# A change to a kernel

A Trainium2 kernel in raw Bass. Each change is traced through the code before it is run; then its result is given, and at the end why.

## The inputs

From the reference program:

~~~python
kernel_name = 'mk_conv_preact_d2_conv_nchw768_9aa759'
~~~

The reference program's inputs, by name, type and shape:

~~~text
x: float32 [2, 768, 64, 64]
L0_conv_in_proj_w: float32 [1536, 768]
L0_conv_conv_w: float32 [1536, 1, 3, 3]
L0_conv_conv_b: float32 [1536]
L0_conv_x_proj_w: float32 [56, 1536]
L0_conv_dt_w: float32 [1, 1536, 48]
L0_conv_dt_b: float32 [1, 1536]
L0_conv_A_log: float32 [1, 1536, 4]
L0_conv_D_param: float32 [1, 1536]
L0_conv_ln_g: float32 [1536]
L0_conv_ln_b: float32 [1536]
L0_conv_out_proj_w: float32 [768, 1536]
L1_conv_w1: float32 [2, 32, 24, 96]
L1_conv_b1: float32 [2, 32, 96]
L1_conv_w2: float32 [2, 32, 96, 24]
L1_conv_b2: float32 [2, 32, 24]
~~~

## The kernel

This version passes the check below. Parts that the changes do not touch are left out, as marked.

~~~python
from contextlib import ExitStack
import numpy as np
import concourse.bass as bass
from concourse import mybir
F32 = mybir.dt.float32
ALU = mybir.AluOpType
ACT = mybir.ActivationFunctionType
AX = mybir.AxisListType
P = 128
NB, C, H, W = 2, 768, 64, 64
L = H * W
DI = 2 * C
NS = 4
RANK = C // 16
KT = C // P
DT = DI // P
NP = DT // 2
ROWS = 4
T = ROWS * W
NCH = H // ROWS
TT = T // P
# ... lines 22 to 32 left out
SHARED = NP - 2
TAPS = [(1, 1), (0, 1), (2, 1), (1, 0), (1, 2), (0, 0), (0, 2), (2, 0), (2, 2)]
PE_TAPS = {SHARED: TAPS[:6], PE_PAIR: TAPS}
# ... lines 36 to 42 left out
def setup_stage(nc, d, k):
    with ExitStack() as ctx:
# ... lines 45 to 50 left out
        group = sb("setup_group", [P, KT, C])
        stats = sb("setup_stats", [P, L // 512, 6])
        agg = sb("setup_agg", [P, KT, NB, 2])
        moments = sb("setup_moments", [P, KT, NB, 2])
# ... lines 55 to 60 left out
        gmean = sb("setup_gmean", [P, KT * NB])
        gvar = sb("setup_gvar", [P, KT * NB])
        gsq = sb("setup_gsq", [P, KT * NB])
# ... lines 64 to 80 left out
        tiles = [(b, t) for b in range(NB) for t in range(KT)]
# ... lines 82 to 119 left out
        def _(dve):
# ... lines 121 to 139 left out
            dve.memset(k.one[:, :], 1.0)
# ... lines 141 to 157 left out
            link(dve.tensor_tensor(moments[:, :, :, 1], moments[:, :, :, 1], var, ALU.add))
# ... lines 159 to 168 left out
            both = ps_group[:, 0:KT * NB * 2].rearrange("p (t b m) -> p (t b) m", b=NB, m=2)
# ... lines 170 to 172 left out
            dve.tensor_scalar(gvar[:, :], gvar[:, :], 0.0, GN_EPS, ALU.max, ALU.add).then_inc(var_ok, 1)
# ... lines 174 to 180 left out
        def _(pe):
# ... lines 182 to 192 left out
            for c in range(KT):
                near = range(max(c - 1, 0), min(c + 2, KT))
# ... lines 195 to 198 left out
class Chunk:
    def __init__(self, c, b=None, i=None, odd=None):
# ... lines 201 to 204 left out
        fixed = isinstance(c, int)
        self.fixed = fixed
        self.there = not fixed or 1 <= c <= NB * NCH
        self.first = fixed and self.there and self.i == 0
        self.last = fixed and self.there and self.i == NCH - 1
        self.rows = ROWS - 1 if self.last else ROWS
    def __add__(self, n):
        if self.fixed:
# ... lines 213 to 224 left out
def scan_stage(nc, d, k):
    with ExitStack() as ctx:
# ... lines 227 to 238 left out
        xn = sb("xn", [P, KT, T])
        x0 = sb("x0", [P, KT, W])
# ... lines 241 to 251 left out
        xt = sb("xt", [P, TT, C])
        side = sb("side", [P, TT, C])
        row0 = sb("row0", [P, DT, W])
        ln = sb("ln", [P, 4, TT])
        ps_o = pb("ps_o", [P, TT, 2, 512])
        ps_i = pb("ps_i", [P, 512])
        ps_d = pb("ps_d", [P, 512])
        ps_x = pb("ps_x", [P, 512])
        ps_y = pb("ps_y", [P, 512])
# ... lines 261 to 265 left out
        conv_done, conv_taken = sem("conv_done"), sem("conv_taken")
        xp_done, xd_ready, bc_out, bc_in = sem("xp_done"), sem("xd_ready"), sem("bc_out"), [sem("b_in"), sem("c_in")]
# ... lines 268 to 272 left out
        ln_step, var_ready, log_ready, rstd_ready = sem("ln_step"), sem("var_ready"), sem("log_ready"), sem("rstd_ready")
        xb_ready, z_ready, zsq_ready, zst_done, zst_kept = sem("xb_ready"), sem("z_ready"), sem("zsq_ready"), sem("zst_done"), sem("zst_kept")
# ... lines 275 to 277 left out
        per_chunk = [
# ... lines 279 to 281 left out
            (y_ready, NP), (y_used, NP), (ysq_ready, NP), (tap_done, TAPPED), (conv_done, 2), (skip_ready, NP), (conv_taken, 1), (bc_out, 16), (bc_in[0], 16), (bc_in[1], 16),
            (z_ready, TT), (zsq_ready, TT), (zst_done, TT), (f1_done, TT), (f1_ready, TT),
            (ln_step, 3), (var_ready, 1), (log_ready, 1), (rstd_ready, 1), (zst_kept, 1),
            (x_normed, 1), (xp_done, 1), (xd_ready, 1), (xb_ready, 1),
# ... lines 286 to 289 left out
        xt_chunks = d.x_tok.rearrange("(g t p) c -> g p t c", t=TT, p=P)
        x2_chunks = d.x2.rearrange("(g t p) c -> g p t c", t=TT, p=P)
        z1_chunks = d.z1.rearrange("b q (i t h) c -> b i h q t c", t=TT, h=2)
        END = Chunk(NB * NCH)
        @block.sync
        def _(sp):
            def load_x(ch):
                if ch.c > 1 if ch.fixed else True:
# ... lines 298 to 302 left out
            def spread_bc(ch):
                sp.wait_ge(xd_ready, ch.c + 1)
                sp.sem_inc(turn, 1)
                for part in bc_in:
                    sp.wait_ge(part, 16 * ch.c)
                    sp.sem_inc(turn, 1)
                sp.dma_start(d.bc.rearrange("o (n t) -> (o n) t", t=T), k.xd[RANK:XR, :]).then_inc(bc_out, 16)
                sp.wait_ge(bc_out, 16 * (ch.c + 1))
                sp.sem_inc(turn, 1)
                for m, used in enumerate((dbu_ready, yc_done)):
                    sp.wait_ge(used, NP * ch.c)
                    sp.sem_inc(turn, 1)
                    sp.dma_start(bc[:, m, :, :].rearrange("p n t -> p (n t)"),
                                 d.bc[:, m * NS * T:(m + 1) * NS * T].to_broadcast([P, NS * T])).then_inc(bc_in[m], 16)
            def store(ch):
                sp.wait_ge(z_ready, TT * ch.c + TT)
                sp.sem_inc(turn, 1)
                sp.dma_start(x2_chunks[ch.c - 1], xt[:, :, :]).then_inc(x2_out, 16)
                sp.wait_ge(f1_ready, TT * ch.c + TT)
                sp.sem_inc(turn, 1)
                for h in range(2):
                    sp.dma_start(z1_chunks[ch.b, ch.i, h], side[h * W:(h + 1) * W, :, :]).then_inc(z1_out, 16)
            def body(ch):
                if (ch + 3).first:
                    sp.wait_ge(in0_done, NP)
                    load_x0((ch + 3).b)
                if (ch + -1).there:
                    store(ch + -1)
                sp.wait_ge(x2_out, 16 * ch.c)
                sp.sem_inc(turn, 1)
                sp.wait_ge(zsq_ready, TT * ch.c)
                sp.sem_inc(turn, 1)
                sp.wait_ge(f1_done, TT * ch.c)
                sp.sem_inc(turn, 1)
                sp.dma_start(xt[:, :, :], xt_chunks[ch.c - 1]).then_inc(xt_in, 16)
                if (ch + 1).there:
                    spread_bc(ch + 1)
                if (ch + 3).there:
                    load_x(ch + 3)
            load_x0(0)
            for c in range(1, 3):
                load_x(Chunk(c))
            spread_bc(Chunk(1))
            load_x(Chunk(3))
            chunk_loop(sp, body)
            store(END)
            sp.wait_ge(x2_out, 16 * (END.c + 1))
            sp.wait_ge(z1_out, 32 * (END.c + 1))
        @block.tensor
        def _(pe):
            def in_proj(ch, p):
                pe.wait_ge(xs_ready, NP * ch.c + p)
                if p == 0:
                    pe.wait_ge(x_normed, ch.c + 1)
                n = ch.rows * W
                for j in range(2):
                    m = (2 * p + j) * P
                    for t in range(KT):
                        last = pe.matmul(ps_i[:, j * T:j * T + n], k.w_in[:, t, m:m + P], xn[:, t, 0:n],
                                         start=(t == 0), stop=(t == KT - 1))
                last.then_inc(in_done, 1)
            def first_row(b, part):
                n = ROW_PARTS.index((b, part))
                pe.wait_ge(x0_normed, b + 1)
                if part.start:
                    pe.wait_ge(row0_ready, n)
                for j, m in enumerate(part):
                    for t in range(KT):
                        last = pe.matmul(ps_x[:, j * W:(j + 1) * W], k.w_in[:, t, m * P:(m + 1) * P], x0[:, t, :],
                                         start=(t == 0), stop=(t == KT - 1))
                last.then_inc(in0_done, 1)
            def convolve(ch, p):
                if p == SHARED:
                    pe.wait_ge(xd_ready, ch.c)
                    if ch.fixed and ch.c == 1:
                        pe.wait_ge(row0_ready, NP)
                else:
                    pe.wait_ge(centre_done, PE_PAIR * ch.c + PE_PAIR)
                pe.wait_ge(xs_ready, NP * ch.c + p + 1)
                if ch.first:
                    pe.wait_ge(xs_zero, 2 * NP * ch.b + p + 1)
                if ch.last:
                    pe.wait_ge(xs_zero, 2 * NP * ch.b + NP + p + 1)
                for j in range(2):
                    out = ps_x[:, j * T:(j + 1) * T].rearrange("p (r w) -> p r w", w=W)
                    for dy, dx in PE_TAPS[p]:
                        a, e = max(0, 1 - dx), W - max(0, dx - 1)
                        last = pe.matmul(out[:, :, a:e], k.conv_diag[:, DIAGS.index((p, j, (dy, dx))), :],
                                         xs[:, 2 * p + j, dy:dy + ROWS, a + dx - 1:e + dx - 1],
                                         start=((dy, dx) == TAPS[0]), stop=((dy, dx) == PE_TAPS[p][-1]), skip_group_check=True)
                last.then_inc(conv_done, 1)
# ... lines 394 to 401 stand in the diff
                for j in range(2):
                    t = 2 * p + j
                    last = pe.matmul(ps_x[0:XR, 0:T], k.w_x[:, t, :], u[:, ch.odd, t, :], start=(t == 0), stop=(t == DT - 1))
                if p == NP - 1:
                    last.then_inc(xp_done, 1)
            def step(ch, p):
                if p == 0:
                    pe.wait_ge(xd_ready, ch.c + 1)
                pe.wait_ge(delta_ready, NP * ch.c + p)
                for j in range(2):
                    m = (2 * p + j) * P
                    last = pe.matmul(ps_d[:, j * T:(j + 1) * T], k.w_dt[0:ONE + 1, m:m + P],
                                     k.xd[0:ONE + 1, :], start=True, stop=True)
                last.then_inc(dt_done, 1)
            def out_proj(ch, p, beside=None):
                pe.wait_ge(y_ready, NP * ch.c + p + 1)
# ... lines 418 to 423 stand in the diff
                    for tt in range(TT):
                        cut = slice(tt * P, (tt + 1) * P)
                        lhs = y[:, p % RING, j, cut]
                        pe.matmul(ps_o[:, tt, 0, 0:CH2 + 1], lhs, k.w_out[:, t, 0:CH2 + 1],
                                  start=(t == 0), stop=(t == DT - 1))
                        if beside is not None:
                            result_sums(beside, 2 * j + tt)
                        pe.matmul(ps_o[:, tt, 1, 0:CH2], lhs, k.w_out[:, t, CH2 + 1:C + 1],
                                  start=(t == 0), stop=(t == DT - 1))
                        last = pe.matmul(ps_y[:, tt:tt + 1], ysq[:, p % 2, j, cut], k.one[:, :],
                                         start=(t == 0 and tt == 0), stop=(t == DT - 1), skip_group_check=True)
                last.then_inc(y_used, 1)
            def transform(ch, tt):
                pe.wait_ge(z_ready, TT * ch.c + tt + 1)
                for j in range(2):
# ... lines 439 to 456 stand in the diff
                prev, nxt, far = ch + -1, ch + 1, ch + 2
                def project(p):
                    if far.there:
                        in_proj(far, p)
                if nxt.there:
                    convolve(nxt, SHARED)
                if prev.there:
                    out_proj(prev, NP - 1)
                step(ch, 2)
                project(0)
                project(1)
                step(ch, 3)
                if nxt.there:
                    convolve(nxt, PE_PAIR)
                if prev.there:
                    for tt in range(TT):
                        transform(prev, tt)
                project(2)
                step(ch, 4)
                out_proj(ch, 0)
                project(3)
# ... lines 478 to 484 stand in the diff
                if nxt.there:
                    for p in range(NP):
                        x_proj(nxt, p)
                out_proj(ch, 2)
                if nxt.there:
                    step(nxt, 0)
                project(5)
                if nxt.there:
                    step(nxt, 1)
                for p in (3, 4):
                    out_proj(ch, p)
            one, two = Chunk(1), Chunk(2)
            for p in range(NP):
                first_row(*ROW_PARTS[p])
                in_proj(one, p)
            for p in (SHARED, PE_PAIR):
                convolve(one, p)
            for p in range(3):
                in_proj(two, p)
            for p in range(NP):
                x_proj(one, p)
            step(one, 0)
            for p in range(3, NP):
                in_proj(two, p)
            step(one, 1)
            chunk_loop(pe, body)
            out_proj(END, NP - 1)
# ... lines 512 to 518 stand in the diff
                act.wait_ge(x_in, 16 * (ch.c + 1))
                for t in range(KT):
                    last = act.activation(xn[:, t, :], xn[:, t, :], ACT.Identity,
                                          bias=k.gn_shift[:, t, ch.b:ch.b + 1], scale=k.gn_scale[:, t, ch.b:ch.b + 1])
                last.then_inc(x_normed, 1)
            def norm_row(b):
                act.wait_ge(x0_in, 16 * (b + 1))
                for t in range(KT):
                    last = act.activation(x0[:, t, :], x0[:, t, :], ACT.Identity,
                                          bias=k.gn_shift[:, t, b:b + 1], scale=k.gn_scale[:, t, b:b + 1])
                last.then_inc(x0_normed, 1)
            def take_row(b, part):
                act.wait_ge(in0_done, ROW_PARTS.index((b, part)) + 1)
                act.activation(row0[:, part.start:part.stop, :], ps_x[:, 0:len(part) * W].rearrange("p (m w) -> p m w", w=W),
                               ACT.Copy).then_inc(row0_ready, 1)
            def take_xs(ch, p):
                a, e = 2 * p, 2 * p + 2
                if p == PE_PAIR:
                    act.wait_ge(conv_done, 2 * ch.c)
                else:
                    act.wait_ge(tap_done, TAPPED * (ch.c - 1) + TAP_END[p])
                if ch.first:
                    act.wait_ge(row0_ready, ROW_END[1] if ch.b else p + 1)
                    act.activation(xs[:, a:e, 1, :], row0[:, a:e, :], ACT.Copy).then_inc(xs_moved, 1)
                else:
                    act.activation(xs[:, a:e, 0:2, :], xs[:, a:e, ROWS:ROWS + 2, :], ACT.Copy).then_inc(xs_moved, 1)
                    act.wait_ge(xs_moved, NP * ch.c + p + 1)
                act.wait_ge(in_done, NP * ch.c + p + 1)
                act.activation(xs[:, a:e, 2:2 + ch.rows, :],
                               ps_i[:, :].rearrange("p (j r w) -> p j r w", j=2, w=W)[:, :, 0:ch.rows, :],
                               ACT.Copy).then_inc(xs_ready, 1)
            def centre(ch, p):
                if not ch.fixed or ch.c > 1:
                    act.wait_ge(y_ready, NP * (ch.c - 2) + p + 1)
                if p in PE_TAPS:
                    act.wait_ge(conv_done, 2 * ch.c + (p - SHARED + 1))
                else:
                    act.wait_ge(xs_ready, NP * ch.c + p + 1)
                for j in range(2):
                    t = 2 * p + j
                    if p in PE_TAPS:
                        last = act.activation(u[:, ch.odd, t, :], ps_x[:, j * T:(j + 1) * T], ACT.Identity, bias=k.conv_b[:, t:t + 1])
                    else:
                        last = act.activation(u[:, ch.odd, t, :], xs[:, t, 1:1 + ROWS, :], ACT.Identity,
                                              bias=k.conv_b[:, t:t + 1], scale=k.conv_w[:, t, 4:5])
                last.then_inc(conv_taken if p == PE_PAIR else centre_done, 1)
            def silu(ch):
                for p in range(NP):
                    if p == PE_PAIR:
                        act.wait_ge(conv_taken, ch.c + 1)
                    else:
                        act.wait_ge(tap_done, TAPPED * ch.c + TAP_END[p])
                    v = u[:, ch.odd, 2 * p:2 * p + 2, :]
                    act.activation(v, v, ACT.Silu).then_inc(u_ready, 1)
                act.preload_act_table_set("natural_log_exp_and_others")
            def take_xd(ch):
                act.wait_ge(xp_done, ch.c + 1)
                act.wait_ge(dt_done, NP * ch.c)
                act.wait_ge(bc_out, 16 * ch.c)
                act.activation(k.xd[0:XR, :], ps_x[0:XR, 0:T], ACT.Copy).then_inc(xd_ready, 1)
            def log_part(ch, p):
                n = NP * ch.c + p
                act.wait_ge(dt_done, n + 1)
                act.wait_ge(delta_ready, n)
                v = q[:, :, :].rearrange("p j n -> p (j n)")
                act.activation(v, ps_d[:, :], ACT.Abs).then_inc(abs_done, 1)
                act.wait_ge(abs_done, n + 1)
                act.activation(v, v, ACT.Exp, scale=-1.0).then_inc(exp_done, 1)
                act.wait_ge(exp_done, n + 1)
                act.activation(v, v, ACT.Ln, bias=1.0).then_inc(q_ready, 1)
            def decay(ch, p):
                act.wait_ge(delta_ready, NP * ch.c + p + 1)
                act.wait_ge(scan_done, NP * ch.c + p)
                for j in range(2):
                    for n in range(NS):
                        a = (2 * p + j) * NS + n
                        last = act.activation(da[:, j, n, 1:T + 1], delta[:, j, :], ACT.Exp, scale=k.a_neg[:, a:a + 1])
                last.then_inc(da_ready, 1)
            def times_d(ch, p):
                act.wait_ge(du_ready, NP * ch.c + p + 1)
                for j in range(2):
                    t = 2 * p + j
                    last = act.activation(u[:, ch.odd, t, :], u[:, ch.odd, t, :], ACT.Copy, scale=k.d_par[:, t:t + 1])
                last.then_inc(skip_ready, 1)
            def square(ch, p):
                act.wait_ge(y_ready, NP * ch.c + p + 1)
                act.wait_ge(y_used, NP * ch.c + p - 1)
                act.activation(ysq[:, p % 2, :, :], y[:, p % RING, :, :], ACT.Square).then_inc(ysq_ready, 1)
            def inverse_deviation(ch):
                act.wait_ge(var_ready, ch.c + 1)
                act.activation(ln[:, 3, :], ln[:, 2, :], ACT.Ln).then_inc(log_ready, 1)
                act.wait_ge(log_ready, ch.c + 1)
                act.activation(ln[:, 3, :], ln[:, 3, :], ACT.Exp, scale=-0.5).then_inc(rstd_ready, 1)
            def square_result(ch, tt):
                act.wait_ge(z_ready, TT * ch.c + tt + 1)
                act.wait_ge(z1_out, 32 * (ch.c + 1))
                act.activation(side[:, tt, :], xt[:, tt, :], ACT.Square).then_inc(zsq_ready, 1)
            def take_transform(ch, tt):
                act.wait_ge(f1_done, TT * ch.c + tt + 1)
                act.wait_ge(zst_done, TT * ch.c)
                act.activation(side[:, tt, :].rearrange("p (j c) -> p j c", j=2), ps_o[:, tt, :, 0:CH2],
                               ACT.Copy).then_inc(f1_ready, 1)
            def body(ch):
                prev, nxt, far = ch + -1, ch + 1, ch + 2
                if nxt.there:
                    take_xs(nxt, 5)
                if prev.there:
                    square(prev, 5)
                times_d(ch, 0)
                if far.there:
                    norm(far)
                act.preload_act_table_set("natural_log_exp_and_others")
                decay(ch, 1)
                log_part(ch, 2)
                if nxt.there:
                    centre(nxt, SHARED)
                for p in range(1, 4):
                    if far.there:
                        take_xs(far, p - 1)
                    if p == 1 and prev.there:
                        inverse_deviation(prev)
                    square(ch, p - 1)
                    times_d(ch, p)
                    if p == 2:
                        if nxt.there:
                            centre(nxt, PE_PAIR)
                        if prev.there:
                            for tt in range(TT):
                                take_transform(prev, tt)
                    if far.there:
                        centre(far, p - 1)
                    decay(ch, p + 1)
                    if p == 3 and prev.there:
                        for tt in range(TT):
                            square_result(prev, tt)
                    log_part(ch, p + 2)
                    if (ch + 3).first and p == 2:
                        norm_row((ch + 3).b)
                    if (ch + 3).first and p == 3:
                        for b, part in ROW_PARTS[NP:]:
                            take_row(b, part)
                if far.there:
                    take_xs(far, 3)
                square(ch, 3)
                times_d(ch, 4)
                if nxt.there:
                    silu(nxt)
                decay(ch, 5)
                if nxt.there:
                    take_xd(nxt)
                if far.there:
                    centre(far, 3)
                    take_xs(far, 4)
                if nxt.there:
                    log_part(nxt, 0)
                square(ch, 4)
                times_d(ch, 5)
                if nxt.there:
                    decay(nxt, 0)
                    log_part(nxt, 1)
            one, two = Chunk(1), Chunk(2)
            norm_row(0)
            norm(one)
            for p in range(NP):
                take_row(*ROW_PARTS[p])
                take_xs(one, p)
                if p < SHARED:
                    centre(one, p)
            norm(two)
            for p in (SHARED, PE_PAIR):
                centre(one, p)
            for p in range(2):
                take_xs(two, p)
                centre(two, p)
            silu(one)
            take_xd(one)
            log_part(one, 0)
            act.wait_ge(carry_zero, 1)
            decay(one, 0)
            for p in range(2, NP - 1):
                take_xs(two, p)
                if p < SHARED:
                    centre(two, p)
            log_part(one, 1)
            chunk_loop(act, body)
            square(END, 5)
            inverse_deviation(END)
            for tt in range(TT):
                take_transform(END, tt)
            for tt in range(TT):
                square_result(END, tt)
        @block.vector
        def _(dve):
            def convolve(ch, p):
                dve.wait_ge(centre_done, PE_PAIR * ch.c + p + 1)
                if ch.first:
                    dve.wait_ge(xs_zero, 2 * NP * ch.b + p + 1)
                if ch.last:
                    dve.wait_ge(xs_zero, 2 * NP * ch.b + NP + p + 1)
                base = TAPPED * ch.c + TAP_END[p] - 2 * len(DVE_TAPS[p])
                for n, (dy, dx) in enumerate(DVE_TAPS[p]):
                    for j in range(2):
                        t = 2 * p + j
                        if n:
                            dve.wait_ge(tap_done, base + 2 * n - 1 + j)
                        a, e = max(0, 1 - dx), W - max(0, dx - 1)
                        out = u[:, ch.odd, t, :].rearrange("p (r w) -> p r w", w=W)[:, :, a:e]
                        dve.scalar_tensor_tensor(out, xs[:, t, dy:dy + ROWS, a + dx - 1:e + dx - 1],
                                                 k.conv_w[:, t, 3 * dy + dx:3 * dy + dx + 1], out,
                                                 ALU.mult, ALU.add).then_inc(tap_done, 1)
            def softplus(ch, p):
                n = NP * ch.c + p
                dve.wait_ge(q_ready, n + 1)
                dve.wait_ge(da_ready, n)
                dve.scalar_tensor_tensor(delta[:, :, :].rearrange("p j n -> p (j n)"), ps_d[:, :], 0.0,
                                         q[:, :, :].rearrange("p j n -> p (j n)"), ALU.max, ALU.add).then_inc(delta_ready, 1)
            def times_u(ch, p):
                n = NP * ch.c + p
                dve.wait_ge(delta_ready, n + 1)
                dve.wait_ge(dbu_ready, n)
                dve.tensor_tensor(du[:, :, :], delta[:, :, :], u[:, ch.odd, 2 * p:2 * p + 2, :], ALU.mult).then_inc(du_ready, 1)
            def first_state(ch, p):
                dve.tensor_copy(st[:, :, :, 0], carry[:, 2 * p:2 * p + 2, :])
            def inflow(ch, p):
                n = NP * ch.c + p
                dve.wait_ge(sum_done, n)
                dve.wait_ge(du_ready, n + 1)
                dve.wait_ge(bc_in[0], 16 * (ch.c + 1))
                dve.tensor_tensor(st[:, :, :, 1:T + 1], du[:, :, None, :].to_broadcast([P, 2, NS, T]),
                                  bc[:, 0:1, :, :].to_broadcast([P, 2, NS, T]), ALU.mult).then_inc(dbu_ready, 1)
            def scan(ch, p):
                n = NP * ch.c + p
                dve.wait_ge(da_ready, n + 1)
                dve.wait_ge(dbu_ready, n + 1)
                states = st[:, :, :, :].rearrange("p j n t -> p (j n t)")
                dve.tensor_tensor_scan(states, da[:, :, :, :].rearrange("p j n t -> p (j n t)"), states, 0.0,
                                       ALU.mult, ALU.add).then_inc(scan_done, 1)
            def keep_state(ch, p):
                n = NP * ch.c + p
                dve.wait_ge(scan_done, n + 1)
                dve.tensor_copy(carry[:, 2 * p:2 * p + 2, :], st[:, :, :, T]).then_inc(carry_kept, 1)
            def times_c(ch, p):
                n = NP * ch.c + p
                dve.wait_ge(bc_in[1], 16 * (ch.c + 1))
                dve.wait_ge(carry_kept, n + 1)
                v = st[:, :, :, 1:T + 1]
                dve.tensor_tensor(v, v, bc[:, 1:2, :, :].to_broadcast([P, 2, NS, T]), ALU.mult).then_inc(yc_done, 1)
            def half_sum(ch, p):
                dve.wait_ge(yc_done, NP * ch.c + p + 1)
                dve.tensor_tensor(st[:, :, 0:2, 1:T + 1], st[:, :, 0:2, 1:T + 1], st[:, :, 2:4, 1:T + 1], ALU.add).then_inc(half_done, 1)
            def state_sum(ch, p):
                n = NP * ch.c + p
                dve.wait_ge(half_done, n + 1)
                dve.wait_ge(y_used, n + 1 - RING)
                dve.tensor_tensor(y[:, p % RING, :, :], st[:, :, 0, 1:T + 1], st[:, :, 1, 1:T + 1], ALU.add).then_inc(sum_done, 1)
            def skip(ch, p):
                n = NP * ch.c + p
                dve.wait_ge(sum_done, n + 1)
                dve.wait_ge(skip_ready, n + 1)
                v = y[:, p % RING, :, :]
                dve.tensor_tensor(v, v, u[:, ch.odd, 2 * p:2 * p + 2, :], ALU.add).then_inc(y_ready, 1)
            def layer_norm(ch):
                n = 3 * ch.c
                mean, sq, var = (ln[:, m, :] for m in range(3))
                dve.wait_ge(y_used, NP * ch.c + NP)
                dve.wait_ge(rstd_ready, ch.c)
                dve.tensor_scalar(mean, ps_o[:, :, 0, CH2], 1.0 / DI, None, ALU.mult).then_inc(ln_step, 1)
                dve.wait_ge(ln_step, n + 1)
                dve.tensor_tensor(sq, mean, mean, ALU.mult).then_inc(ln_step, 1)
                dve.wait_ge(ln_step, n + 2)
                dve.scalar_tensor_tensor(var, ps_y[:, 0:TT], 1.0 / DI, sq, ALU.mult, ALU.subtract).then_inc(ln_step, 1)
                dve.wait_ge(ln_step, n + 3)
                dve.tensor_scalar(var, var, 0.0, LN_EPS, ALU.max, ALU.add).then_inc(var_ready, 1)
            def result(ch):
                dve.wait_ge(rstd_ready, ch.c + 1)
                dve.wait_ge(xb_ready, ch.c + 1)
                for tt in range(TT):
                    tile = xt[:, tt, :].rearrange("p (j c) -> p j c", j=2)
                    dve.scalar_tensor_tensor(tile, ps_o[:, tt, :, 0:CH2], ln[:, 3, tt:tt + 1], tile,
                                             ALU.mult, ALU.add).then_inc(z_ready, 1)
# ... lines 799 to 805 stand in the diff
                    after, q_ = (ch, p + 1) if p + 1 < NP else (nxt, 0)
                    conv, r = (nxt, p + 2) if p + 2 < NP else (far, p + 2 - NP)
                    scan(ch, p)
# ... lines 809 to 816 stand in the diff
                    half_sum(ch, p)
                    if p == NP - 1 and ch.last and after.there:
                        dve.wait_ge(carry_kept, NP * ch.c + NP)
                        dve.memset(carry[:, :, :], 0.0).then_inc(carry_zero, 1)
                        dve.wait_ge(carry_zero, 2 + ch.b)
                    if after.there:
                        first_state(after, q_)
                    state_sum(ch, p)
                    if after.there:
                        inflow(after, q_)
                    skip(ch, p)
                    if p == 1 and prev.there:
                        result(prev)
                    if conv.there and r < PE_PAIR:
# ... lines 831 to 836 stand in the diff
            dve.memset(carry[:, :, :], 0.0).then_inc(carry_zero, 1)
            dve.wait_ge(carry_zero, 1)
            for p in range(PE_PAIR):
                convolve(one, p)
            for p in range(2):
                convolve(two, p)
            softplus(one, 0)
            times_u(one, 0)
            first_state(one, 0)
            inflow(one, 0)
            chunk_loop(dve, body)
            layer_norm(END)
            result(END)
            keep_sums(END)
        @block.gpsimd
        def _(pool):
            for s, n in per_chunk:
                pool.sem_inc(s, n)
            def edge(ch):
                for p in range(NP):
                    if ch.first:
                        if p == PE_PAIR:
                            pool.wait_ge(conv_done, 2 * ch.c)
                        else:
                            pool.wait_ge(tap_done, TAPPED * (ch.c - 1) + TAP_END[p])
                        pool.memset(xs[:, 2 * p:2 * p + 2, 0, :], 0.0).then_inc(xs_zero, 1)
                    if ch.last:
                        pool.wait_ge(xs_moved, NP * ch.c + p + 1)
                        pool.memset(xs[:, 2 * p:2 * p + 2, ROWS + 1, :], 0.0).then_inc(xs_zero, 1)
            def body(ch):
                if (ch + 2).there:
                    edge(ch + 2)
                pool.wait_ge(xt_in, 16 * (ch.c + 1))
                for tt in range(TT):
                    last = pool.tensor_tensor(xt[:, tt, :], xt[:, tt, :], k.bv[:, :], ALU.add)
                last.then_inc(xb_ready, 1)
            edge(Chunk(1))
            chunk_loop(pool, body)
def mlp_stage(nc, d, k):
    with ExitStack() as ctx:
        def sb(name, shape):
            return ctx.enter_context(nc.sbuf_tensor(name, shape, F32))
        def pb(name, shape):
            return ctx.enter_context(nc.psum_tensor(name, shape, F32))
        def sem(name):
            return ctx.enter_context(nc.semaphore(name))
        PAD = 16
        NPOS = KW * H
        QC = C // 4
        UNITS = 16
        zt = sb("zt", [P, 2, KW, C + PAD])
        zt0 = sb("zt0", [P, C + PAD])
        w1 = sb("mlp_w1", [P, BP, HM * P])
        w2 = sb("mlp_w2", [P, BP, HM, 2 * PC])
        b1 = sb("mlp_b1", [P, BP, HM])
        b2 = sb("mlp_b2", [P, BP, 2 * PC])
        f_h = sb("f_h", [P, 3, 2, H])
        i_h = sb("i_h", [P, P])
        spec = sb("spec", [P, 2, NPOS])
        hid = sb("hid", [P, 2, HM, NPOS])
        val = sb("val", [P, 2, KW // 2, 2 * PC])
        clip = sb("clip", [P, 2, KW // 2, 2 * PC])
        shr = sb("shr", [P, KW // 2, 2, C])
        inv = sb("inv", [P, KW, C])
        cols = sb("cols", [P, KW, C])
        member = sb("member", [P, KT, NG])
        ones = sb("mlp_ones", [H, P])
        gm = sb("gm", [P, NB, NG])
        gv = sb("gv", [P, NB, NG])
# ... lines 906 to 933 left out
        def images(engine, step, end=None):
# ... lines 935 to 945 left out
        def _(sp):
# ... lines 947 to 957 left out
            def store(b, n, t, quarter):
                part = slice(quarter * QC, (quarter + 1) * QC)
                hold(cols_ready, UNITS * (n + 2) + UNITS // 4 * (quarter + 1))
                if t < NST:
                    for r in range(2):
                        sp.dma_start(z2_cols[b, r, :, t * KW:(t + 1) * KW, part],
                                     cols[r * H:(r + 1) * H, :, part]).then_inc(z2_out[quarter], 16)
                else:
                    hold(z2_out[quarter], 32 * (n + 2))
                    sp.dma_start(d.z2[b, :, 0:2, part], cols[0:H, 0:2, part]).then_inc(z2_out[quarter], 32)
            def step(b, n, t):
# ... lines 969 to 974 left out
                for quarter in range(4):
# ... lines 976 to 979 left out
                    part = slice(quarter * QC, (quarter + 1) * QC)
                    for f in range(2):
                        for r in range(2):
                            sp.dma_start(inv[r * H:(r + 1) * H, f:m:2, part],
                                         shr[f * H:(f + 1) * H, 0:m // 2, r, part]).then_inc(inv_in[quarter], 16)
# ... lines 985 to 1000 left out
        def _(pe):
            pe.wait_ge(table_in, 16 * 3)
            for b in range(NB):
                for t in range(KT):
                    pe.matmul(ps_c[:, b * NG:(b + 1) * NG], k.sums[:, b, t:t + 1].to_broadcast([P, P]),
                              member[:, t, :], start=(t == 0), stop=(t == KT - 1))
# ... lines 1007 to 1033 left out
            def second(n, a, width):
# ... lines 1035 to 1037 left out
                for f in range(width // 2):
                    for t in (1, 0, 2):
# ... lines 1040 to 1042 left out
                        last = pe.matmul(out, hid[:, a % 2, t, f * P:(f + 1) * P], w,
                                         start=(t == 1), stop=(t != 1), skip_group_check=True)
# ... lines 1045 to 1107 left out
        def _(dve):
# ... lines 1109 to 1116 left out
            for b in range(NB):
                for j in range(2):
                    per_channel = (ps_h[:, 2 * b + j, 0:CH2] if b * 2 + j < HM else ps_v[:, 0, 0:CH2]).rearrange("p (g c) -> p g c", c=GC)
                    last = dve.tensor_reduce(gm[:, b, j * BP:(j + 1) * BP], per_channel, AX.X, ALU.add)
# ... lines 1121 to 1127 left out
            dve.tensor_scalar(gt[:, :, :], gv[:, :, :], 0.0, GN_EPS, ALU.max, ALU.add).then_inc(var_ok, 1)
# ... lines 1129 to 1132 left out
            for table, out in ((gv, scale), (gm, shift)):
                pairs = table[:, :, :].rearrange("p b (a e) -> p b a e", e=2)
                link(dve.tensor_scalar(pick[:, :, :], pairs[:, :, :, 0], k.mask[:, 0:1], None, ALU.mult))
                for b in range(NB):
                    last = dve.scalar_tensor_tensor(out[:, b, :], pairs[:, b, :, 1], k.mask[:, 1:2], pick[:, b, :],
                                                    ALU.mult, ALU.add)
# ... lines 1139 to 1145 left out
            def take_spec(n, a, buf, width):
# ... lines 1147 to 1150 left out
                if buf is None:
                    dve.wait_ge(spec_ready, BP * (n + 2) + a + 1)
                    dve.tensor_scalar(spec[0:H, a % 2, 0:1], spec[0:H, a % 2, 0:1], now[0:H, 1, a:a + 1], None,
                                      ALU.add).then_inc(dc_done, 1)
            def relu(n, a, width):
# ... lines 1156 to 1158 left out
                dve.tensor_scalar(hid[:, a % 2, t, 0:width * H], ps_h[:, t, 0:width * H], b1[:, a, t:t + 1], 0.0,
                                  ALU.add, ALU.max).then_inc(hid_dve, 1)
            def shrink(n, a, width):
# ... lines 1162 to 1165 left out
                dve.tensor_tensor(v, ps_v[:, a % 2, 0:m * 2 * PC].rearrange("p (f c) -> p f c", f=m),
                                  b2[:, a:a + 1, :].to_broadcast([P, m, 2 * PC]), ALU.add).then_inc(val_ready, 1)
# ... lines 1168 to 1190 left out
def last_stage(nc, d, k):
    with ExitStack() as ctx:
# ... lines 1193 to 1245 left out
        def _(dve):
            with dve.Fori(0, N // 2) as i:
                for e in range(2):
# ... lines 1249 to 1251 left out
                    for t in range(U):
                        dve.wait_ge(back, U * (m + 2) + t + 1)
                        dve.tensor_tensor(o[:, e, t, :].rearrange("p (j c) -> p j c", j=2), ps[:, e, t, :, 0:CH2],
                                          x[:, e, t, :].rearrange("p (j c) -> p j c", j=2), ALU.add).then_inc(summed, 1)
# ... lines 1256 to 1264 left out
def build(nc, d):
    with ExitStack() as kept:
# ... lines 1267 to 1269 left out
        k.sums = keep(kept, "sums", [P, NB, KT])
        k.mask = keep(kept, "mask", [P, 2])
        with ExitStack() as first:
            k.w_in = keep(first, "w_in", [P, KT, DI])
            k.w_out = keep(first, "w_out", [P, DT, C + 1])
            k.one = keep(first, "one", [P, 1])
# ... lines 1276 to 1282 left out
            k.gn_scale = keep(first, "gn_scale", [P, KT, NB])
            k.gn_shift = keep(first, "gn_shift", [P, KT, NB])
# ... lines 1285 to 1291 left out
def constants():
# ... lines 1293 to 1314 left out
    tables = dict(
        f_w=np.kron(two, f) * norm, i_w=np.kron(two, i) * norm, f_h=f_h * norm, i_h=i_h * norm,
        group=group.reshape(KT, P, C).transpose(1, 0, 2), member=member.reshape(KT, P, NG).transpose(1, 0, 2),
# ... lines 1318 to 1376 left out
~~~

## The check

Each version is built for the chip and then run in the instruction-level simulator with its race detector on. The run must end, and the outputs must be finite and agree with the reference within bounds. A version can fail by a data race, a semaphore race, a deadlock, NaN or inf, wrong values, a read of memory that it has not written, or a refusal by the build. The simulator fills memory that was never written with NaN and refuses most reads of bytes that still belong to an earlier tile.

## Change 1, to the kernel above

~~~diff
--- before.py
+++ after.py
@@ -394,8 +394,6 @@
             def x_proj(ch, p):
                 if p == 0:
                     pe.wait_ge(conv_taken, ch.c + 1)
-                    if not ch.fixed or ch.c > 1:
-                        pe.wait_ge(zst_kept, ch.c - 1)
                     if (ch + 2).first:
                         pe.wait_ge(row0_ready, ROW_END[(ch + 2).b])
                 pe.wait_ge(u_ready, NP * ch.c + p + 1)
@@ -418,6 +416,8 @@
                 if p == 0:
                     pe.wait_ge(f1_ready, TT * ch.c)
                     pe.wait_ge(var_ready, ch.c)
+                    if not ch.fixed or ch.c > 1:
+                        pe.wait_ge(zst_kept, ch.c - 1)
                 pe.wait_ge(ysq_ready, NP * ch.c + p + 1)
                 for j in range(2):
                     t = 2 * p + j
@@ -439,18 +439,13 @@
                     last = pe.matmul(ps_o[:, tt, j, 0:CH2], k.f_w[:, :], xt[:, tt, j * CH2:(j + 1) * CH2],
                                      start=True, stop=True)
                 last.then_inc(f1_done, 1)
-            def result_sums(ch, part):
-                if part == 0:
-                    if (ch + 2).there:
-                        pe.wait_ge(conv_taken, ch.c + 3)
-                    else:
-                        pe.wait_ge(xd_ready, END.c + 1)
+            def result_sums(ch, part, alone=False):
                 tt, half = part // 2, part % 2
                 if half == 0:
                     pe.wait_ge(zsq_ready, TT * ch.c + tt + 1)
                 for t in range(half * KT // 2, (half + 1) * KT // 2):
-                    last = pe.matmul(ps_x[:, t:t + 1], side[:, tt, t * P:(t + 1) * P], k.one[:, :],
-                                     start=(part == 0 and t == 0), stop=(tt == TT - 1), skip_group_check=True)
+                    last = pe.matmul(ps_y[:, TT + t:TT + t + 1], side[:, tt, t * P:(t + 1) * P], k.one[:, :],
+                                     start=(alone and part == 0 and t == 0), stop=(tt == TT - 1), skip_group_check=True)
                 if half:
                     last.then_inc(zst_done, 1)
             def body(ch):
@@ -478,7 +473,7 @@
                 step(ch, 5)
                 out_proj(ch, 1, beside=prev if prev.there else None)
                 if (ch + 3).first:
-                    pe.wait_ge(zst_kept, ch.c)
+                    pe.wait_ge(conv_taken, nxt.c + 1)
                     for b, part in ROW_PARTS[NP:]:
                         first_row(b, part)
                 project(4)
@@ -512,7 +507,9 @@
             for tt in range(TT):
                 transform(END, tt)
             for part in range(4):
-                result_sums(END, part)
+                if part == 0:
+                    pe.wait_ge(var_ready, END.c + 1)
+                result_sums(END, part, alone=True)
         @block.scalar
         def _(act):
             def norm(ch):
@@ -799,7 +796,7 @@
             def keep_sums(ch):
                 dve.wait_ge(zst_done, TT * ch.c + TT)
                 dve.wait_ge(zst_kept, ch.c)
-                dve.tensor_tensor(k.sums[:, ch.b, :], k.sums[:, ch.b, :], ps_x[:, 0:KT], ALU.add).then_inc(zst_kept, 1)
+                dve.tensor_tensor(k.sums[:, ch.b, :], k.sums[:, ch.b, :], ps_y[:, TT:TT + KT], ALU.add).then_inc(zst_kept, 1)
             def body(ch):
                 prev, nxt, far = ch + -1, ch + 1, ch + 2
                 for p in range(NP):
@@ -809,8 +806,6 @@
                     if after.there:
                         softplus(after, q_)
                     keep_state(ch, p)
-                    if p == 4 and prev.there:
-                        keep_sums(prev)
                     times_c(ch, p)
                     if after.there:
                         times_u(after, q_)
@@ -831,6 +826,8 @@
                         convolve(conv, r)
                     if p == 0 and prev.there:
                         layer_norm(prev)
+                    if p == 4 and prev.there:
+                        keep_sums(prev)
             one, two = Chunk(1), Chunk(2)
             dve.memset(da[:, :, :, 0], 0.0)
             dve.memset(k.sums[:, :, :], 0.0)
~~~

### Trace

1. Hunks in order.
- H1, `x_proj` (PE): drops `wait_ge(zst_kept, ch.c - 1)` before writes to `ps_x`.
- H2, `out_proj` (PE): adds that wait at `p == 0`; touches `ps_o`, `ps_y`.
- H3, `result_sums` (PE): drops the `conv_taken` and `xd_ready` waits; output moves from `ps_x[:, t]` to `ps_y[:, TT + t]`; `start` only when `alone`.
- H4, PE body: before `first_row`, `zst_kept >= ch.c` becomes `conv_taken >= nxt.c + 1`.
- H5, PE tail: adds `var_ready >= END.c + 1`, passes `alone=True`.
- H6, `keep_sums` (DVE): reads `ps_y[:, TT:TT + KT]`.
- H7, H8, DVE body: `keep_sums(prev)` moves to the end of trip `p == 4`.

2. Numbers. KT = 6, DT = 12, NP = 6, T = 256, TT = 2, END.c = 32. `per_chunk` gives every listed semaphore one chunk's worth at the start, so the step for chunk c brings a count-1 semaphore to c + 1. `keep_sums(c)` gives `zst_kept` = c + 1, `layer_norm(c)` gives `var_ready` = c + 1. `ps_y` is 512 fp32, one bank. Columns 0..1 hold the y sums, columns 2..7 now hold the z sums; all in bounds. PE writing PSUM and DVE reading one PSUM input are legal. No space is added.

3. Accumulation bits. Does `result_sums` with `start` false add onto old data? The Trainium skill, page "PSUM — Partial Sum Buffer", states that a first matmul clears the written-bits of the whole bank over the quadrants it writes, and that a later matmul without the flag overwrites where the bit is clear. `out_proj(c, 0)` has `start=(t == 0 and tt == 0)` on `ps_y[:, 0:1]`, with 128 output partitions. In `out_proj(c, 1, beside=prev)` the parts run as `2 * j + tt` = 0, 1, 2, 3. Parts 0 and 1 (tt 0) overwrite columns 2..4 and 5..7, parts 2 and 3 (tt 1) add. The values of the sums are right at that moment. In the tail, `alone` sets `start` on part 0, t 0, after `var_ready >= 33` shows `layer_norm(32)` has read columns 0..1. Closed.

4. Bank sharing of `ps_y`. PE writes to this bank in `out_proj(c, p)` for p = 0..4 of body c, and for p = 5 at the head of body c + 1. DVE now reads it twice per body: `layer_norm(prev)` and `keep_sums(prev)`. The same page warns that two engines on one bank and quadrant at once collide even at disjoint columns, so each read must be ordered against every PE write to the bank. `layer_norm(prev)` is covered on both sides: `y_used >= NP * ch.c + NP` before it, `var_ready >= ch.c` in `out_proj(c, 0)` after it.

5. `keep_sums(c - 1)` in DVE body c, against earlier writes. Take c = 2. The DVE order in trip p = 4 is `scan(2, 4)`, ..., `state_sum(2, 4)`, `inflow(2, 5)`, `skip(2, 4)`, possibly a convolve, then `keep_sums(1)`. Its waits are `zst_done >= 4`, met inside `out_proj(2, 1)`, and `zst_kept >= 1`. `state_sum(2, 4)` waits `y_used >= n + 1 - RING` with n = 16, that is 17 - RING. `y_used` reaches 12 + p + 1 when `out_proj(2, p)` ends, so this covers p = 4 - RING at most. The definition of RING is left out; even RING = 1 covers only `out_proj(2, 3)`.

6. The same read against `out_proj(2, 4)`. That call waits `y_ready >= 17`, incremented by `skip(2, 4)`, and `ysq_ready >= 17`, from `square(2, 4)`, which waits `y_ready >= 17` and `y_used >= 15`. Does either pass through `keep_sums(1)`? `skip(2, 4)` precedes it on DVE. The ACT steps ahead of `square(2, 4)` include `decay(2, 5)` (`delta_ready >= 18`, `scan_done >= 17`, both from trip 4 before `skip`), `take_xd(3)` and `log_part(3, 0)` (`delta_ready >= 18`), `centre(4, 3)` (`y_ready >= 16`) and `take_xs(4, 4)` (`tap_done` for chunk 3, SHARED pair). In trip 4 the DVE convolve is `(far, 0)`; pair 4 of chunk 3 was convolved in trip 2. None of these is incremented at or after `keep_sums(1)`. In the other direction `keep_sums(1)` waits for no `y_used` of 17. So the matmul `ps_y[:, tt:tt + 1]` of `out_proj(2, 4)` and the DVE read of `ps_y[:, 2:8]` are ordered neither way, in one bank on all four quadrants. With RING >= 2 `out_proj(2, 3)` is in question too.

7. Does H2 close it? `out_proj(c, 0)` waits `zst_kept >= c - 1`, which `keep_sums(c - 2)` supplies. For c = 2 this is 1, met by the starting value; for c = 3 it is 2, from `keep_sums(1)`. It orders the next body's clearing matmul and overwrite after the read, which `y_ready` from `skip(3, 0)` follows as well. It sits under `p == 0` only and does nothing for p = 4 of body 2. The gap repeats at c = 17 (`y_ready >= 107`) and c = 32. It first arises in body 2, since `prev.there` is false for c = 1. `out_proj(2, 5)` waits on `skip(2, 5)`, issued after `keep_sums(1)`.

8. H1. `ps_x` no longer holds the sums, so DVE does not read it. `x_proj` keeps `conv_taken >= ch.c + 1`, which covers ACT's last `centre` read. No hazard on `ps_x` goes with the removed wait.

9. H3's removed waits and H4. `conv_taken >= ch.c + 3` in the old code is a constant as printed for the `ps_x` use; the sums no longer touch `ps_x`. `first_row` writes `ps_x` after `convolve(nxt, PE_PAIR)`, and the new `conv_taken >= nxt.c + 1` is incremented by `centre(nxt, PE_PAIR)`, the read of that data. ACT issues it at p = 2, before `take_row` at p = 3, and it needs only `conv_done`, which PE gave earlier. No cycle forms.

10. Deadlock from H7/H8 and H5. `keep_sums(1)` waits on `out_proj(2, 1)`, which needs `zsq_ready` from `square_result(1, tt)` at ACT p = 3; ACT reaches that after `decay(2, 4)`, which needs DVE trip 3 only. The read now stands later than before, and its only PE waiter is in the next body. In the tail, `keep_sums(31)` precedes `layer_norm(32)` on DVE, `var_ready` reaches 33, and `keep_sums(32)` waits `zst_done >= 66` with no PE write after it.

11. Weighing. Values are right by step 3, and no wait hangs. The one fault is the unordered pair of step 6: a DVE read of bank `ps_y` against PE writes to other columns of that bank, structurally unordered from body 2 onward. The columns are disjoint, so detection depends on the check working per bank, which its list of failures includes. The forecast is a data race reported as a PSUM bank conflict on `ps_y`.

Verdict before the run: it fails with a data race (chance of passing: 22 in 100).

### Result

The version failed with a data race.

~~~text
PsumBankConflict: PSUM bank conflict (core 0): PE WRITE(ps_y) and the earlier DVE READ(ps_y) both use PSUM bank 7, partitions 0-31, and nothing orders them: the earlier instruction is DVE instruction #551 and engine PE is only synchronized with DVE instructions through #524.
Prior Instruction I-8530 : DVE TensorTensor wait:S[zst_kept]>=R[DVE_tmp_8230] out=[dt.float32@sums_set:[[12, 128], [1, 6]]] in=[dt.float32@sums_set:[[12, 128], [1, 6]], dt.float32@ps_y_set+2:[[512, 128], [1, 6]]] op=AluOpType.add  update:S[zst_kept]++1
Current Instruction I-1813 :  PE Matmult out=[dt.float32@ps_y_set:[[512, 128], [1, 1]]] in=[dt.float32@one_set:[[1, 128], [1, 1]], dt.float32@ysq_set:[[1024, 128], [1, 128]]] start_tensor_calc=False stop_tensor_calc=False tile_size=(128, 128) tile_position=(0, 0) 
~~~

## Trying a fix

Step 6 found this: DVE #551 is `keep_sums` reading `ps_y` from column 2, and PE, synchronized through #524, writes column 0 in bank 7, as `out_proj(ch, 4)` does. The read needs `out_proj(ch, 4)` behind it and `out_proj(ch, 5)` ahead, hence trip 5 before `skip`.

~~~diff
--- before.py
+++ after.py
@@ -820,4 +820,7 @@
                     if after.there:
                         inflow(after, q_)
+                    if p == NP - 1 and prev.there:
+                        dve.wait_ge(y_used, NP * ch.c + NP - 1)
+                        keep_sums(prev)
                     skip(ch, p)
                     if p == 1 and prev.there:
@@ -827,6 +830,4 @@
                     if p == 0 and prev.there:
                         layer_norm(prev)
-                    if p == 4 and prev.there:
-                        keep_sums(prev)
             one, two = Chunk(1), Chunk(2)
             dve.memset(da[:, :, :, 0], 0.0)
~~~

`y_used` at `NP * ch.c + 5` puts every earlier bank write before the read; `skip(ch, 5)` then releases `out_proj(ch, 5)` after it. The risk is deadlock: `step(nxt, 1)` stands before `out_proj(ch, 4)` on PE and needs `softplus(nxt, 0)`, but that DVE issue precedes the new wait in trip 5. `square(ch, 4)` needs nothing later either. The tail call gains no wait, so its count stays reachable. Chance of passing: 88 in 100.

The patched version passed the check.

The run confirms that bank `ps_y` is now ordered in the simulator; the patched version was not run on a chip. The patch orders the read after `out_proj(ch, p)` for p = 2, 3 and 4 alike. "Step 6 found this" and "as `out_proj(ch, 4)` does" are false: in a looped body `step(nxt, 1)` already orders that call after the old read, so the write is `out_proj(ch, 2)`. In such a body the read did not need `out_proj(ch, 4)` behind it; in body 32 nothing ordered the two. The trip-4 place of `keep_sums` is given up: DVE now holds `skip(ch, 5)` until `out_proj(ch, 4)` ends.

## Why change 1 failed

The reported write is `out_proj(ch, 2)`. Its operands (column 0, `ysq` offset 0, no start) leave p = 2 or 4. The register in the read's wait puts it in a looped body, where `nxt.there` holds. There `step(nxt, 1)` runs on PE before `out_proj(ch, 3)` and `out_proj(ch, 4)` and waits for `softplus(nxt, 0)`, which DVE issued in trip 5, after `keep_sums`. Only p = 2 was left open there.

Before the change only `layer_norm` read this bank, fenced by `y_used` and `var_ready`. The rule comes from the Trainium skill, "PSUM — Partial Sum Buffer": two engines on one bank and quadrant at once collide even at disjoint columns. An overlap on a chip would raise an error and could corrupt the read (not run).

In the patched version `y_used` puts the read after these writes, and `y_ready` from `skip(ch, 5)` puts `out_proj(ch, 5)` after the read.

The trace in hindsight. The forecast of a bank conflict was right. Step 4 decided it by requiring order per bank, but steps 6 and 7 then picked the wrong write.

Step 11 is false in "The one fault is the unordered pair of step 6". The trace never tested `out_proj(2, 2)`: `state_sum(2, 4)` waits for `y_used >= 17 - RING` and that call gives 15, so its pair is open for RING >= 3. Step 6 is false for its own pair, and for `out_proj(2, 3)`: `step(3, 1)` precedes both calls on PE and waits for `delta_ready >= 19`, which `softplus(3, 0)` gives after `keep_sums(1)`. So step 7's gap at p = 4 does not exist in bodies 2 and 17; it is open only in body 32, where `nxt.there` is false. The patched version has none of these pairs.

Step 5 rested on the left-out `RING`; the reported pair could not be open for `RING` below 3. The result settles step 11's doubt: the check works per bank. Step 11 is false that the list of failures includes this: the printed list names a data race and no bank. Step 9 is false in two details that leave its conclusion standing: `ch.c + 3` follows the chunk and is no constant, and `centre(nxt, PE_PAIR)` waits for `y_ready` of the chunk before `ch` as well as for `conv_done`. The patched version keeps the sums in `ps_y` and its outputs agree with the reference, which bears out step 3's accumulation argument in the simulator.

To carry over. When a PSUM result moves into spare columns of a bank that PE is still accumulating into, list every PE write in the loop body to that bank and the reader's quadrants and find, for each, the wait, its own, the reader's or one earlier on either queue, that orders it before or after the new reader. A wait under one index such as `p == 0` covers only that call and those after it.
